# A change to a kernel

A Trainium2 kernel in raw Bass. Each change is traced through the code before it is run; then its result is given, and at the end why.

## The inputs

From the reference program:

~~~python
kernel_name = 'mk_adj_resnorm_d1_adj_512_e4be7f'
_drawn_inputs = setup_inputs
def setup_inputs(seed: int = 0):
    np.random.seed(seed)
    _w = jnp.asarray
    def _rec_inputs():
        import jax
        import jax.numpy as jnp
        _gk = jax.random.key(seed)
        x = 7.22e-05 + 1 * jax.random.normal(jax.random.fold_in(_gk, 1), (16, 1024, 512), jnp.float32)
        _a = jax.random.bernoulli(jax.random.fold_in(_gk, 2), 0.015625, (1024, 1024))
        _a = jnp.logical_or(_a, jnp.swapaxes(_a, -1, -2))
        _a = jnp.logical_or(_a, jnp.eye(1024, dtype=bool))
        _af = _a.astype(jnp.float32)
        adj = _af
        return x, adj
    x, adj = _rec_inputs()
    def _L0_gnn_setup():
        import jax, jax.numpy as jnp
        import numpy as np
        B, N, D = (8, 2048, 512)
        key = jax.random.key(seed)
        k1, k2, k3, k4, k5 = jax.random.split(key, 5)
        neuron_states = jax.random.normal(k1, (B, N, D), dtype=jnp.float32)
        adjacency = jax.random.randint(k2, (N, N), 0, 2).astype(jnp.float32)
        scale = 1.0 / np.sqrt(D)
        Wq = jax.random.normal(k3, (D, D), dtype=jnp.float32) * scale
        Wk = jax.random.normal(k4, (D, D), dtype=jnp.float32) * scale
        Wv = jax.random.normal(k5, (D, D), dtype=jnp.float32) * scale
        return {'neuron_states': neuron_states, 'adjacency': adjacency, 'Wq': Wq, 'Wk': Wk, 'Wv': Wv}
    _L0_gnn_all = _L0_gnn_setup()
    _L0_gnn_in = {k: v for k, v in _L0_gnn_all.items() if k in ('Wq', 'Wk', 'Wv', )}
    del _L0_gnn_all
    return {
        "x": x,
        "adj": adj,
        "L0_gnn_Wq": _L0_gnn_in["Wq"],
        "L0_gnn_Wk": _L0_gnn_in["Wk"],
        "L0_gnn_Wv": _L0_gnn_in["Wv"],
    }
def setup_inputs(seed=0):
    import zlib
    import numpy as np
    out = dict(_drawn_inputs(seed))
    spreads = {}
    factors = {}
    for name, (base, spread) in spreads.items():
        noise = np.random.default_rng([zlib.crc32(name.encode()), seed]).standard_normal(out[name].shape)
        drawn = base * np.exp(spread * noise) if base else spread * noise
        out[name] = jnp.asarray(drawn.astype(out[name].dtype))
    for name, factor in factors.items():
        out[name] = (out[name] * factor).astype(out[name].dtype)
    return out
~~~

## The kernel

This version passes the check below. Parts that the changes do not touch are left out, as marked.

~~~python
from contextlib import ExitStack
import concourse.bass as bass
from concourse import mybir
F32 = mybir.dt.float32
F32R = mybir.dt.float32r
ALU = mybir.AluOpType
ACT = mybir.ActivationFunctionType
AX = mybir.AxisListType
P = 128
BANK = 512
DMA = 16
EPS = 1e-5
X11, X12, X22, S1, S2, S3, S4 = range(7)
B11, B21, B22, T1, T2, T3, T4 = range(7)
LEFT = {1: X11, 2: X12, 3: S4, 4: X22, 5: S1, 6: S2, 7: S3}
RIGHT = {1: B11, 2: B21, 3: B22, 4: T4, 5: T1, 6: T2, 7: T3}
Y_ROUNDS = (1, 5, 2, 6, 4, 7, 3)
S_ROUNDS = (1, 6, 2, 7, 5, 4, 3)
V_ROUNDS = (1, 6, 2, 7, 5, 4, 3)
X_PIECES = (X22, X11, X12, S1, S3, S2, S4)
X_SUMS = (S1, S3, S2, S4)
def adjacency_attention_layernorm(nc, x, xT, adj, wq, wk, wvT, a_kept, w_kept, out):
    B, N, D = x.shape
    KD = D // P
    MT = N // P
    HALVES = N // BANK
    Q = 32
    HT = MT // 2
    assert D == BANK and HALVES == 2 and KD == 4 and MT == 8
    Y_COUNT = 14
    S_COUNT = 28
    V_COUNT = 14
    WSLOTS = 4
    COPIES = (P // Q) ** 2
    SQRING = 2
    CRING = 3
    RRING = 4
    with ExitStack() as ctx:
        def sb(name, shape, dt):
            return ctx.enter_context(nc.sbuf_tensor(name, shape, dt))
        def sem(name):
            return ctx.enter_context(nc.semaphore(name))
# ... lines 43 to 46 left out
        rel = sb("rel", [P, MT, N], F32)
        scr = sb("scr", [P, 6, N], F32)
# ... lines 49 to 52 left out
        block_sums = sb("block_sums", [P, N // Q], F32)
        quad_sums = sb("quad_sums", [P, MT, P // Q], F32)
# ... lines 55 to 61 left out
        banks = ctx.enter_context(nc.psum_tensor("banks", [P, 8, BANK], F32))
        bank = [banks[:, i, :] for i in range(8)]
        wqk_loaded = [sem(f"wqk_loaded{k}") for k in range(KD)]
        wv_loaded = sem("wv_loaded")
        x_loaded = [sem(f"x_loaded{n}") for n in range(2)]
# ... lines 67 to 70 left out
        w_stored = [sem(f"w_stored{i}") for i in range(WSLOTS)]
        a_loaded = sem("a_loaded")
        w_loaded = sem("w_loaded")
        const_set = sem("const_set")
        w_hi_made = sem("w_hi_made")
        w_split = sem("w_split")
        wv_sum = sem("wv_sum")
        wv_hi_made = sem("wv_hi_made")
        wv_split = sem("wv_split")
# ... lines 80 to 82 left out
        a_split = sem("a_split")
        x_hi_made = sem("x_hi_made")
        x_split = sem("x_split")
        x_sum = sem("x_sum")
        y_done = sem("y_done")
        y_p1 = sem("y_p1")
        y_w = sem("y_w")
        y_q = sem("y_q")
# ... lines 91 to 98 left out
        s_done = sem("s_done")
        s_p1 = sem("s_p1")
# ... lines 101 to 125 left out
        blocks_summed = sem("blocks_summed")
        quads_placed = sem("quads_placed")
# ... lines 128 to 144 left out
        adj_slot = {0: 0, 1: 1, 4: 2, 5: 3, 2: 4, 3: 5, 6: 0, 7: 1}
        x_raw = scr[:, 0:4, :]
        def raw_block(n, d):
            return x_raw[:, 2 * d:2 * d + 2, n * BANK:(n + 1) * BANK]
        x21_raw = raw_block(1, 0)
        raw_of = {X11: raw_block(0, 0), X12: raw_block(0, 1), X22: raw_block(1, 1)}
        raw_of.update({S1: raw_of[X22], S3: x21_raw, S2: raw_of[X11], S4: raw_of[X12]})
        x_place = {q: i + 1 for i, q in enumerate(X_PIECES)}
        x_sum_place = {q: i + 1 for i, q in enumerate(X_SUMS)}
        def c11(i):
            return rel[:, i, 0:BANK]
        def c12(i):
            return rel[:, i, BANK:N]
        def c21(i):
            return rel[:, HT + i, 0:BANK]
# ... lines 160 to 177 left out
        V_BLOCKS = ((0, 0), (1, 1), (1, 0), (0, 1))
# ... lines 179 to 184 left out
        def v_count(b, k, i):
            return b * V_COUNT + (2 * V_ROUNDS.index(k) + i + 1)
# ... lines 187 to 195 left out
        ADDED = len(added_order)
        SQUARES = len(square_order)
# ... lines 198 to 201 left out
        w_stage = rel[:, :, :].rearrange("p m (a n) -> p (m a) n", n=BANK)
        wq_raw, wk_raw, a_sums = (w_stage[:, KD * i:KD * (i + 1), :] for i in (0, 2, 3))
        def staged(first):
            return yv[:, first * BANK:(first + KD) * BANK].rearrange("p (i n) -> p i n", n=BANK)
        wq_hi, wq_lo, wk_hi, wk_lo = (staged(first) for first in (0, 8, 12, 22))
        wv_raw = res
        def wv_block(d, e):
            return wv_raw[:, 2 * d:2 * d + 2, e * 2 * P:(e + 1) * 2 * P]
        def wv_sum_block(i):
            return w_stage[:, 8 + 2 * i, :].rearrange("p (d e) -> p d e", d=2)
        wv_raw_of = {B11: wv_block(0, 0), B21: wv_block(1, 0), B22: wv_block(1, 1),
                     T1: wv_sum_block(0), T2: wv_sum_block(1), T3: wv_block(0, 1), T4: wv_block(1, 0)}
        WV_PIECES = (B11, B21, B22, T1, T3, T2, T4)
        WV_SUMS = (T1, T3, T2, T4)
        wv_slot = [squares[:, :, :], square_sum[:, :, :], v_raw[:, 0:2, :], v_raw[:, 2:4, :]]
        w_kept_v = w_kept.rearrange("p (h q n) -> p q h n", h=2, n=BANK)
        def wv_part(i, h):
            return wv_slot[i % WSLOTS][:, h, :].rearrange("p (d e) -> p d e", d=2)
        def w_v(w):
            return w.rearrange("(k p) d -> p k d", p=P)
        A_BANK = 4
        def a_block(d, e):
            return banks[:, A_BANK + 2 * d:A_BANK + 2 * d + 2, e * 2 * P:(e + 1) * 2 * P]
        def a_sum_block(i):
# ... lines 226 to 229 left out
        A_PIECES = (B11, T1, B21, T2, T4, T3, B22)
        A_SUMS = (T1, T3, T2, T4)
        A_HI = (B11, B21, B22, T1, T2, T4, T3)
# ... lines 233 to 235 left out
        def cols(i):
            return slice(i * P, (i + 1) * P)
        block = ctx.enter_context(nc.Block())
        @block.sync
        def _(sp):
            def load_adj(m):
                sp.dma_start(scr[:, adj_slot[m], :], adj_v[:, m, :]).then_inc(adj_loaded[m], DMA)
            def load_x(b):
                for n in (1, 0):
                    rows = slice(n * BANK, (n + 1) * BANK)
                    sp.dma_start(x_raw[:, :, rows], xT_v[b, :, :, rows]).then_inc(x_loaded[n], DMA)
            def load_res(b, t):
                sp.dma_start(res[:, t % RRING, :], x_v[b, :, t, :]).then_inc(res_loaded[t % RRING], DMA)
            for k in range(KD):
                sp.dma_start(wq_raw[:, k, :], w_v(wq)[:, k, :]).then_inc(wqk_loaded[k], DMA)
                sp.dma_start(wk_raw[:, k, :], w_v(wk)[:, k, :]).then_inc(wqk_loaded[k], DMA)
            load_x(0)
            for h in range(2):
                sp.dma_start(wv_raw[:, 2 * h:2 * h + 2, :], w_v(wvT)[:, 2 * h:2 * h + 2, :]).then_inc(wv_loaded, DMA)
            load_adj(2)
            load_adj(3)
            def store_wv(i):
                sp.wait_ge(wv_split, i + 1)
                sp.dma_start(w_kept_v[:, WV_PIECES[i], :, :], wv_slot[i % WSLOTS]).then_inc(w_stored[i % WSLOTS], DMA)
            for i in range(3):
                store_wv(i)
            def store(b, t):
                sp.wait_ge(normed, b * MT + (t + 1))
                sp.dma_start(out_v[b, :, t, :], res[:, t % RRING, :]).then_inc(out_stored[t % RRING], DMA)
            def wait_stored(b, t):
                sp.wait_ge(out_stored[t % RRING], b * (2 * DMA) + (t // RRING + 1) * DMA)
            def batch(b, first, last):
                sp.wait_ge(x_split, b * 7 + 7)
                for m in (0, 1, 4, 5):
                    load_adj(m)
                if first:
                    sp.wait_ge(a_split, 7)
                    sp.dma_start(a_kept, aw[:, :].bitcast(F32)).then_inc(a_stored, DMA)
                    for i in range(3, 7):
                        store_wv(i)
                    for t in range(RRING):
                        load_res(0, t)
                    for i in range(WSLOTS):
                        sp.wait_ge(w_stored[i], 2 * DMA if i < 3 else DMA)
                    sp.wait_ge(a_stored, DMA)
                sp.wait_ge(y_done, b * Y_COUNT + Y_COUNT)
                sp.dma_start(aw[:, :].bitcast(F32), w_kept).then_inc(w_loaded, DMA)
                sp.wait_ge(s_m12, b * HT + 1)
                load_adj(6)
                sp.wait_ge(s_m12, b * HT + 2)
                load_adj(7)
                if not last:
                    sp.wait_ge(s_m21, b * HT + HT)
                    sp.wait_ge(s_m22, b * HT + HT)
                    load_x(b + 1)
                    sp.wait_ge(s_m12, b * HT + HT)
                    load_adj(2)
                    load_adj(3)
                    sp.wait_ge(v_done, b * V_COUNT + V_COUNT)
                    sp.dma_start(aw[:, :].bitcast(F32), a_kept).then_inc(a_loaded, DMA)
                for t in range(MT):
                    store(b, t)
                    if t > 0:
                        wait_stored(b, t - 1)
                        if t - 1 < RRING:
                            load_res(b, t - 1 + RRING)
                        elif not last:
                            load_res(b + 1, t - 1 - RRING)
                wait_stored(b, MT - 1)
                if not last:
                    load_res(b + 1, MT - 1 - RRING)
# ... lines 307 to 311 left out
        def _(pe):
            def product(bank_ap, pairs, first, ready=None):
                on = not first
                for i, ((l_hi, l_lo), (r_hi, r_lo)) in enumerate(pairs):
# ... lines 316 to 318 left out
                    pe.matmul(bank_ap, l_hi, r_lo, start=False, stop=False, skip_group_check=on)
                    mm = pe.matmul(bank_ap, l_lo, r_hi, start=False, stop=i == len(pairs) - 1, skip_group_check=on)
                return mm
            for k in range(KD):
                pe.wait_ge(w_split, 2 * k + 2)
                for j in range(KD):
                    l_hi, l_lo = wq_hi[:, k, cols(j)], wq_lo[:, k, cols(j)]
# ... lines 326 to 331 left out
            def y_products(b):
                pe.wait_ge(a_loaded, b * DMA + DMA)
                for k in Y_ROUNDS:
                    left, right = LEFT[k], RIGHT[k]
                    pe.wait_ge(x_split, b * 7 + x_place[left])
                    pe.wait_ge(a_split, a_place[right])
                    if k == 6:
                        pe.wait_ge(a_sum, a_sum_place[T3])
                    for j in range(2):
                        if k == 1:
# ... lines 342 to 417 left out
            def outputs(b):
                v_order = (4, 5, 6, 7, 0, 1, 2, 3)
                for t in range(MT):
# ... lines 421 to 427 left out
                    product(bank[t],
                            [((chunk_hi[c][:, m, :], chunk_lo[c][:, m, :]), (v_hi[:, m, :], v_lo[:, m, :]))
                             for m in v_order], True, ready).then_inc(o_done, 1)
            def batch(b):
                y_products(b)
                s_products(b, 0)
                s_products(b, 1)
                v_products(b)
                outputs(b)
            with pe.Fori(0, B) as b:
                batch(b)
        @block.scalar
        def _(act):
            def x_piece(b, q):
                if q == X22:
                    act.wait_ge(x_loaded[1], b * DMA + DMA)
                elif q in (X11, X12):
                    act.wait_ge(x_loaded[0], b * DMA + DMA)
                else:
                    act.wait_ge(x_sum, b * 4 + x_sum_place[q])
                act.activation(x_hi[:, q, :, :], raw_of[q], ACT.Copy).then_inc(x_hi_made, 1)
            for k in range(KD):
                act.wait_ge(wqk_loaded[k], 2 * DMA)
                act.activation(wq_hi[:, k, :], wq_raw[:, k, :], ACT.Copy).then_inc(w_hi_made, 1)
                act.activation(wk_hi[:, k, :], wk_raw[:, k, :], ACT.Copy).then_inc(w_hi_made, 1)
            for q in (X22, X11, X12):
                x_piece(0, q)
            def wv_hi_piece(i):
                q = WV_PIECES[i]
                if q in WV_SUMS:
                    act.wait_ge(wv_sum, WV_SUMS.index(q) + 1)
                else:
                    act.wait_ge(wv_loaded, 2 * DMA)
                if i >= WSLOTS:
                    act.wait_ge(w_stored[i - WSLOTS], DMA)
                act.activation(wv_part(i, 0).bitcast(F32R), wv_raw_of[q], ACT.Copy).then_inc(wv_hi_made, 1)
            def a_hi_piece(q):
                if q in A_SUMS:
                    act.wait_ge(a_sum, a_sum_place[q])
                else:
                    act.wait_ge(a_done, 2 if q == B11 else KD)
                act.activation(a_hi[:, q, :, :], a_raw_of[q], ACT.Copy).then_inc(a_hi_made, 1)
            x_piece(0, S1)
            for i in range(3):
                wv_hi_piece(i)
            act.wait_ge(a_done, 2)
            act.activation(a12_raw, a_block(0, 1), ACT.Copy)
            for q in (B11, B21, B22, T1):
                a_hi_piece(q)
            x_piece(0, S3)
            a_hi_piece(T2)
            def y_hi_piece(b, q, j, source):
                act.activation(y_hi[:, q, j, :], source, ACT.Copy).then_inc(y_hi_made[q], 1)
            def y_first(b):
                for j in range(2):
                    act.wait_ge(y_done, y_count(b, 1, j))
                    act.activation(y_p1_raw[j], y_bank["a"][j], ACT.Copy).then_inc(y_p1, 1)
            def y_blocks(b, first):
                for j in range(2):
                    act.wait_ge(y_done, y_count(b, 2, j))
                    act.activation(y_c11_raw[j], y_bank["a"][j], ACT.Copy).then_inc(y_c11, 1)
                    y_hi_piece(b, B11, j, y_bank["a"][j])
                if first:
                    for i in range(3, 7):
                        wv_hi_piece(i)
                for j in range(2):
                    act.wait_ge(y_done, y_count(b, 4, j))
                    y_hi_piece(b, T3, j, y_bank["b"][j])
                for j in range(2):
                    act.wait_ge(y_t2, b * 2 + (j + 1))
                    y_hi_piece(b, T2, j, y_t2_raw[j])
                for j in range(2):
                    act.wait_ge(y_c22, b * 2 + (j + 1))
                    y_hi_piece(b, B22, j, y_b22_raw[j])
                for j in range(2):
                    act.wait_ge(y_c12, b * 2 + (j + 1))
                    y_hi_piece(b, B21, j, y_b21_raw[j])
            def y_t1_block(b, j):
                act.wait_ge(y_t1, b * 2 + (j + 1))
                y_hi_piece(b, T1, j, y_t1_raw[j])
            def y_last_block(b):
                for j in range(2):
                    act.wait_ge(y_t4, b * 2 + (j + 1))
                    y_hi_piece(b, T4, j, y_t4_raw[j])
            def s_copy(b, i):
                act.wait_ge(s_done, s_count(b, 1, i))
                act.activation(c21(i), s_bank[i // 2]["a"][i % 2], ACT.Copy).then_inc(s_p1, 1)
            def square(b, name, i):
                act.wait_ge(masked_sem[name], b * HT + (i + 1))
# ... lines 517 to 524 left out
            def chunk(b, t):
                if t < CRING:
                    act.wait_ge(s_done, b * S_COUNT + S_COUNT)
                    for masked in (s_m11, s_m22, s_m21, s_m12):
                        act.wait_ge(masked, b * HT + HT)
                else:
                    act.wait_ge(o_done, b * MT + (t - CRING + 1))
                act.activation(chunk_hi[t % CRING], rel[:, :, cols(t)], ACT.Copy).then_inc(chunk_hi_made, 1)
            def v_copy(b, i):
                act.wait_ge(v_done, v_count(b, 1, i))
                act.activation(v_p1_raw[i], v_bank["a"][i], ACT.Copy).then_inc(v_p1, 1)
            def v_hi_piece(b, block, i):
                if block == (0, 0):
                    act.wait_ge(v_done, v_count(b, 2, i))
                    source = v_bank["a"][i]
                if block == (1, 1):
                    act.wait_ge(v_c22, b * 2 + (i + 1))
                    source = v_c22_raw[i]
                if block == (1, 0):
                    act.wait_ge(v_c21, b * 2 + (i + 1))
                    source = v_p1_raw[i]
                if block == (0, 1):
                    act.wait_ge(v_c12, b * 2 + (i + 1))
                    source = v_u2_raw[i]
                act.activation(v_block(v_hi, *block, i), pair_of(source), ACT.Copy).then_inc(v_hi_made, 1)
            def batch(b, first, last):
                if not first:
                    y_first(b)
                y_blocks(b, first)
                if first:
                    for i in range(WSLOTS):
                        act.wait_ge(w_stored[i], 2 * DMA if i < 3 else DMA)
                s_copy(b, 0)
                y_t1_block(b, 0)
                s_copy(b, 1)
                y_t1_block(b, 1)
                y_last_block(b)
                for name, i in square_order[0:6]:
                    square(b, name, i)
                s_copy(b, 2)
                s_copy(b, 3)
                for name, i in square_order[6:SQUARES - 1]:
                    square(b, name, i)
                v_copy(b, 0)
                square(b, *square_order[SQUARES - 1])
                v_copy(b, 1)
                chunk(b, 0)
                v_hi_piece(b, (0, 0), 0)
                chunk(b, 1)
                v_hi_piece(b, (0, 0), 1)
                chunk(b, 2)
                for block in V_BLOCKS[1:]:
                    for i in range(2):
                        v_hi_piece(b, block, i)
                for t in range(MT):
                    if not last:
                        for q in {0: (X22,), 1: (X11, X12), 2: (S1,), 3: (S3,), 4: (S2,), 5: (S4,)}.get(t, ()):
                            x_piece(b + 1, q)
                    if t + CRING < MT:
                        chunk(b, t + CRING)
            y_first(0)
            x_piece(0, S2)
            for q in (T4, T3):
                a_hi_piece(q)
            x_piece(0, S4)
            batch(0, True, False)
            with act.Fori(1, B - 1) as b:
                batch(b, False, False)
            batch(B - 1, False, True)
        @block.vector
        def _(dve):
            def x_piece(b, q):
                dve.wait_ge(x_hi_made, b * 7 + x_place[q])
                dve.tensor_tensor(x_lo[:, q, :, :], raw_of[q], x_hi[:, q, :, :].bitcast(F32),
                                  ALU.subtract).then_inc(x_split, 1)
            for k in range(KD):
                dve.wait_ge(w_hi_made, 2 * k + 1)
                dve.tensor_tensor(wq_lo[:, k, :], wq_raw[:, k, :], wq_hi[:, k, :].bitcast(F32),
                                  ALU.subtract).then_inc(w_split, 1)
                dve.wait_ge(w_hi_made, 2 * k + 2)
                dve.tensor_tensor(wk_lo[:, k, :], wk_raw[:, k, :], wk_hi[:, k, :].bitcast(F32),
                                  ALU.subtract).then_inc(w_split, 1)
            for q in (X22, X11, X12):
                x_piece(0, q)
            def a_sum_of(q):
                if q == T1:
                    dve.wait_ge(a_hi_made, a_hi_place[B11])
                    dve.tensor_tensor(a_raw_of[T1], a12_raw, a_block(0, 0), ALU.subtract).then_inc(a_sum, 1)
                if q == T3:
                    dve.wait_ge(a_hi_made, a_hi_place[B22])
                    dve.tensor_tensor(a_raw_of[T3], a_block(1, 1), a12_raw, ALU.subtract).then_inc(a_sum, 1)
                if q == T2:
                    dve.wait_ge(a_sum, a_sum_place[T1])
                    dve.tensor_tensor(a_raw_of[T2], a_block(1, 1), a_raw_of[T1], ALU.subtract).then_inc(a_sum, 1)
                if q == T4:
                    dve.wait_ge(a_sum, a_sum_place[T2])
                    dve.tensor_tensor(a_raw_of[T4], a_raw_of[T2], a_block(1, 0), ALU.subtract).then_inc(a_sum, 1)
            def a_lo_piece(q):
                dve.wait_ge(a_hi_made, a_hi_place[q])
                dve.tensor_tensor(a_lo[:, q, :, :], a_raw_of[q], a_hi[:, q, :, :].bitcast(F32),
                                  ALU.subtract).then_inc(a_split, 1)
            x_piece(0, S1)
            a_sum_of(T1)
            a_lo_piece(B11)
            a_sum_of(T3)
            a_lo_piece(T1)
            a_sum_of(T2)
            a_lo_piece(B21)
            a_sum_of(T4)
            a_lo_piece(T2)
            x_piece(0, S3)
            x_piece(0, S2)
            def y_lo_piece(b, q, j, source):
                dve.wait_ge(y_hi_made[q], b * 2 + (j + 1))
                dve.tensor_tensor(y_lo[:, q, j, :], source, y_hi[:, q, j, :].bitcast(F32),
                                  ALU.subtract).then_inc(y_split[q], 1)
            def y_first(b):
                bb = y_bank["b"]
                for j in range(2):
                    dve.wait_ge(y_p1, b * 2 + (j + 1))
                    dve.wait_ge(y_done, y_count(b, 5, j))
                    dve.tensor_tensor(y_b22_raw[j], bb[j], y_p1_raw[j], ALU.add).then_inc(y_w, 1)
            def y_blocks(b, first):
                a, bb, c = y_bank["a"], y_bank["b"], y_bank["c"]
                for j in range(2):
                    y_lo_piece(b, B11, j, a[j])
                if first:
                    dve.wait_ge(a_split, 7)
                for j in range(2):
                    dve.wait_ge(y_w, b * 2 + (j + 1))
                    dve.wait_ge(y_done, y_count(b, 6, j))
                    dve.tensor_tensor(y_b21_raw[j], c[j], y_b22_raw[j], ALU.add).then_inc(y_q, 1)
                for j in range(2):
                    dve.wait_ge(y_c11, b * 2 + (j + 1))
                    dve.wait_ge(y_hi_made[T3], b * 2 + (j + 1))
                    dve.tensor_tensor(y_t2_raw[j], bb[j], y_c11_raw[j], ALU.add).then_inc(y_t2, 1)
                    y_lo_piece(b, T3, j, bb[j])
                for j in range(2):
                    y_lo_piece(b, T2, j, y_t2_raw[j])
                for j in range(2):
                    dve.wait_ge(y_done, y_count(b, 7, j))
                    dve.tensor_tensor(y_b22_raw[j], c[j], y_b22_raw[j], ALU.add).then_inc(y_c22, 1)
                for j in range(2):
                    dve.wait_ge(y_q, b * 2 + (j + 1))
                    dve.wait_ge(y_done, y_count(b, 3, j))
                    dve.tensor_tensor(y_b21_raw[j], a[j], y_b21_raw[j], ALU.add).then_inc(y_c12, 1)
                for j in range(2):
                    y_lo_piece(b, B21, j, y_b21_raw[j])
# ... lines 673 to 710 left out
            def v_lo_piece(b, block, i, source):
                dve.wait_ge(v_hi_made, b * 8 + (2 * V_BLOCKS.index(block) + i + 1))
                dve.tensor_tensor(v_block(v_lo, *block, i), pair_of(source), v_block(v_hi, *block, i).bitcast(F32),
                                  ALU.subtract).then_inc(v_split, 1)
            def v_sum(b, k, i):
                a, bb, c = (v_bank[n][i] for n in ("a", "b", "c"))
                if k == 6:
                    dve.wait_ge(v_p1, b * 2 + (i + 1))
                    dve.wait_ge(v_done, v_count(b, 6, i))
                    dve.tensor_tensor(v_u2_raw[i], c, v_p1_raw[i], ALU.add).then_inc(v_u2, 1)
                if k == 7:
                    dve.wait_ge(blocks_turned, b * HALVES + (HALVES + HALVES))
                    dve.wait_ge(v_done, v_count(b, 7, i))
                    dve.tensor_tensor(v_c22_raw[i], c, v_p1_raw[i], ALU.add).then_inc(v_r, 1)
                if k == 5:
                    dve.wait_ge(v_r, b * 2 + (i + 1))
                    dve.wait_ge(v_done, v_count(b, 5, i))
                    dve.tensor_tensor(v_c22_raw[i], bb, v_c22_raw[i], ALU.add).then_inc(v_c22, 1)
                if k == 4:
                    dve.wait_ge(v_done, v_count(b, 4, i))
                    dve.tensor_tensor(v_p1_raw[i], c, v_p1_raw[i], ALU.add).then_inc(v_c21, 1)
                if k == 3:
                    dve.wait_ge(v_u2, b * 2 + (i + 1))
                    dve.wait_ge(v_done, v_count(b, 3, i))
                    dve.tensor_tensor(v_u2_raw[i], bb, v_u2_raw[i], ALU.add).then_inc(v_c12, 1)
            def chunk(b, t):
                dve.wait_ge(chunk_hi_made, b * MT + (t + 1))
                dve.tensor_tensor(chunk_lo[t % CRING], rel[:, :, cols(t)], chunk_hi[t % CRING].bitcast(F32),
                                  ALU.subtract).then_inc(chunk_split, 1)
            def turn_squares(b):
                dve.wait_ge(square_added, b * ADDED + (ADDED + SQRING))
                for h in range(HALVES):
                    dve.transpose(squares[:, h, :], square_sum[:, h, :]).then_inc(blocks_turned, 1)
            def norms(b):
                dve.wait_ge(blocks_turned, b * HALVES + (HALVES + HALVES))
                dve.tensor_reduce(block_sums[:, :], squares[:, :, :].rearrange("p h (c q) -> p (h c) q", q=Q),
                                  AX.X, ALU.add).then_inc(blocks_summed, 1)
                dve.wait_ge(blocks_summed, b + 1)
                for to in range(P // Q):
                    for of in range(P // Q):
                        dve.tensor_copy(quad_sums[Q * to:Q * (to + 1), :, of],
                                        block_sums[Q * of:Q * (of + 1), to::P // Q]).then_inc(quads_placed, 1)
                dve.wait_ge(quads_placed, b * COPIES + COPIES)
                dve.tensor_reduce(norm2[:, :], quad_sums[:, :, :], AX.X, ALU.add).then_inc(norm2_made, 1)
            def output(b, t):
                slot = t % RRING
                dve.wait_ge(res_loaded[slot], b * (2 * DMA) + (t // RRING + 1) * DMA)
                dve.wait_ge(rnorm_made, b + 1)
                dve.wait_ge(o_done, b * MT + (t + 1))
                dve.scalar_tensor_tensor(out=res[:, slot, :], in0=bank[t], scalar=rnorm[:, t:t + 1],
                                         in1=res[:, slot, :], op0=ALU.mult, op1=ALU.add).then_inc(o_taken, 1)
                dve.wait_ge(o_taken, b * MT + (t + 1 + MT))
                dve.bn_stats(stats[:, :], res[:, slot, :])
                dve.drain()
                dve.bn_aggr(mean_var[:, :], stats[:, :]).then_inc(mean_var_made, 1)
                dve.wait_ge(mean_var_made, b * MT + (t + 1))
                dve.tensor_scalar(var_eps[:, :], mean_var[:, 1:2], EPS, None, ALU.add).then_inc(var_made, 1)
            def normalise(b, t):
                slot = t % RRING
                dve.wait_ge(rstd_made, b * MT + (t + 1))
                dve.tensor_scalar(res[:, slot, :], res[:, slot, :], mean_var[:, 0:1], rstd[:, 0:1],
                                  ALU.subtract, ALU.mult).then_inc(normed, 1)
            def batch(b, first, last):
                if not first:
                    y_first(b)
                y_blocks(b, first)
                s_blocks(b, 0)
                s_blocks(b, 1)
                v_sum(b, 6, 0)
                v_sum(b, 6, 1)
                chunk(b, 0)
                v_lo_piece(b, (0, 0), 0, v_bank["a"][0])
                v_lo_piece(b, (0, 0), 1, v_bank["a"][1])
                turn_squares(b)
                v_sum(b, 7, 0)
                v_sum(b, 7, 1)
                v_sum(b, 5, 0)
                chunk(b, 1)
                v_sum(b, 5, 1)
                for i in range(2):
                    v_lo_piece(b, (1, 1), i, v_c22_raw[i])
                for i in range(2):
                    v_sum(b, 4, i)
                for i in range(2):
                    v_lo_piece(b, (1, 0), i, v_p1_raw[i])
                for i in range(2):
                    v_sum(b, 3, i)
                for i in range(2):
                    v_lo_piece(b, (0, 1), i, v_u2_raw[i])
                chunk(b, 2)
                norms(b)
                for t in range(MT):
                    if not last:
                        for q in {0: (X22,), 1: (X11, X12), 2: (S1,), 3: (S3,), 4: (S2,), 5: (S4,)}.get(t, ()):
                            x_piece(b + 1, q)
                    output(b, t)
                    if t + CRING < MT:
                        chunk(b, t + CRING)
                    normalise(b, t)
            y_first(0)
            for q in (T4, T3, B22):
                a_lo_piece(q)
            x_piece(0, S4)
            batch(0, True, False)
            with dve.Fori(1, B - 1) as b:
                batch(b, False, False)
            batch(B - 1, False, True)
        @block.gpsimd
        def _(pool):
            pool.memset(minus_half[:, :], -0.5).then_inc(const_set, 1)
            pool.sem_inc(o_taken, MT)
            pool.sem_inc(square_added, SQRING)
            pool.sem_inc(blocks_turned, HALVES)
            pool.sem_inc(a_loaded, DMA)
            pool.wait_ge(const_set, 1)
            def x_sum_of(b, q):
                if q == S1:
                    pool.wait_ge(x_split, b * 7 + x_place[X22])
                    pool.tensor_tensor(raw_of[S1], x21_raw, raw_of[X22], ALU.add).then_inc(x_sum, 1)
                if q == S3:
                    pool.wait_ge(x_sum, b * 4 + x_sum_place[S1])
                    pool.wait_ge(x_loaded[0], b * DMA + DMA)
                    pool.tensor_tensor(raw_of[S3], raw_of[X11], x21_raw, ALU.subtract).then_inc(x_sum, 1)
                if q == S2:
                    pool.wait_ge(x_split, b * 7 + x_place[X11])
                    pool.wait_ge(x_sum, b * 4 + x_sum_place[S3])
                    pool.tensor_tensor(raw_of[S2], raw_of[S1], raw_of[X11], ALU.subtract).then_inc(x_sum, 1)
                if q == S4:
                    pool.wait_ge(x_split, b * 7 + x_place[X12])
                    pool.wait_ge(x_sum, b * 4 + x_sum_place[S2])
                    pool.tensor_tensor(raw_of[S4], raw_of[X12], raw_of[S2], ALU.subtract).then_inc(x_sum, 1)
            for q in X_SUMS:
                x_sum_of(0, q)
            def wv_lo_piece(i):
                pool.wait_ge(wv_hi_made, i + 1)
                pool.tensor_tensor(wv_part(i, 1).bitcast(F32R), wv_raw_of[WV_PIECES[i]], wv_part(i, 0),
                                   ALU.subtract).then_inc(wv_split, 1)
            for i in range(3):
                wv_lo_piece(i)
            pool.tensor_tensor(wv_raw_of[T1], wv_block(0, 1), wv_block(0, 0), ALU.subtract).then_inc(wv_sum, 1)
            pool.wait_ge(wv_sum, 1)
            pool.tensor_tensor(wv_raw_of[T3], wv_block(1, 1), wv_block(0, 1), ALU.subtract).then_inc(wv_sum, 1)
            pool.tensor_tensor(wv_raw_of[T2], wv_block(1, 1), wv_raw_of[T1], ALU.subtract).then_inc(wv_sum, 1)
            pool.wait_ge(wv_sum, 3)
            pool.wait_ge(wv_split, 2)
            pool.tensor_tensor(wv_raw_of[T4], wv_block(1, 0), wv_raw_of[T2], ALU.subtract).then_inc(wv_sum, 1)
            for i in range(3, 7):
                wv_lo_piece(i)
# ... lines 859 to 865 left out
            def y_lo_piece(b, q, j, source):
                pool.wait_ge(y_hi_made[q], b * 2 + (j + 1))
                pool.tensor_tensor(y_lo[:, q, j, :], source, y_hi[:, q, j, :].bitcast(F32),
                                   ALU.subtract).then_inc(y_split[q], 1)
            def y_blocks(b):
                t1_raw(b, 0)
                t1_raw(b, 1)
                y_lo_piece(b, T1, 0, y_t1_raw[0])
                t4_raw(b, 0)
                y_lo_piece(b, T1, 1, y_t1_raw[1])
                t4_raw(b, 1)
                y_lo_piece(b, T4, 0, y_t4_raw[0])
                y_lo_piece(b, T4, 1, y_t4_raw[1])
# ... lines 879 to 882 left out
            def add_square(b, name, i):
# ... lines 884 to 887 left out
                pool.tensor_tensor(square_sum[:, h, :], square_sum[:, h, :], squares[:, n % SQRING, :],
                                   ALU.add).then_inc(square_added, 1)
            def s_blocks(b):
                for name, i in square_order:
                    if name == "m22" and i % 2 == 0:
                        mask22(b, i)
                        mask22(b, i + 1)
                    if (name, i) not in firsts:
                        add_square(b, name, i)
            def power_norm(b):
                pool.wait_ge(norm2_made, b + 1)
                pool.tensor_tensor(rnorm[:, :], norm2[:, :], minus_half[:, :], ALU.pow).then_inc(rnorm_made, 1)
            def power_var(b, t):
                pool.wait_ge(var_made, b * MT + (t + 1))
                pool.tensor_tensor(rstd[:, :], var_eps[:, :], minus_half[:, 0:1], ALU.pow).then_inc(rstd_made, 1)
            def batch(b, last):
                y_blocks(b)
                s_blocks(b)
                power_norm(b)
                if not last:
                    x_sum_of(b + 1, S1)
                    x_sum_of(b + 1, S3)
                power_var(b, 0)
                if not last:
                    x_sum_of(b + 1, S2)
                power_var(b, 1)
                if not last:
                    x_sum_of(b + 1, S4)
                for t in range(2, MT):
                    power_var(b, t)
            with pool.Fori(0, B - 1) as b:
                batch(b, False)
            batch(B - 1, True)
def kernel(x, adj, L0_gnn_Wq, L0_gnn_Wk, L0_gnn_Wv):
# ... lines 922 to 934 left out
    args = [nc.dram_tensor(name, a.shape, mybir.dt.from_np(a.dtype), kind="ExternalInput").ap()
            for name, a in arrays.items()]
    a_kept = nc.dram_tensor("a_kept", (P, 14 * BANK), F32).ap()
    w_kept = nc.dram_tensor("w_kept", (P, 14 * BANK), F32).ap()
    out = nc.dram_tensor("out", x.shape, mybir.dt.from_np(x.dtype), kind="ExternalOutput").ap()
# ... lines 940 to 943 left out
~~~

## The check

Each version is built for the chip and then run in the instruction-level simulator with its race detector on. The run must end, and the outputs must be finite and agree with the reference within bounds. A version can fail by a data race, a semaphore race, a deadlock, NaN or inf, wrong values, a read of memory that it has not written, or a refusal by the build. The simulator fills memory that was never written with NaN and refuses most reads of bytes that still belong to an earlier tile. The race detector takes semaphore waits and drains, with what follows from them, as order. Queue order serves between TensorE's matmuls and transposes, except in the row-tile case below; on another engine it does not order a compute instruction's write after an earlier compute instruction's read, whatever the distance. It also counts as data races, when nothing orders them, two engines on one PSUM bank and 32-partition quadrant, reads included; two matmuls from different row tiles of one tiling mode into one bank and quadrant; and two Pool instructions in which different Q7 cores both read or both write the same 16 partitions, the cores being counted from each operand's start partition. A wait on an engine's compute instruction covers its earlier compute instructions. Most reads of SBUF or PSUM bytes last written under another tensor's name are refused, padding included.

## Change 1, to the kernel above

~~~diff
--- before.py
+++ after.py
@@ -2,6 +2,7 @@
 import concourse.bass as bass
 from concourse import mybir
 F32 = mybir.dt.float32
+BF16 = mybir.dt.bfloat16
 F32R = mybir.dt.float32r
 ALU = mybir.AluOpType
 ACT = mybir.ActivationFunctionType
@@ -17,7 +18,7 @@
 Y_ROUNDS = (1, 5, 2, 6, 4, 7, 3)
 S_ROUNDS = (1, 6, 2, 7, 5, 4, 3)
 V_ROUNDS = (1, 6, 2, 7, 5, 4, 3)
-X_PIECES = (X22, X11, X12, S1, S3, S2, S4)
+X_PIECES = (X22, X11, S1, X12, S3, S2, S4)
 X_SUMS = (S1, S3, S2, S4)
 def adjacency_attention_layernorm(nc, x, xT, adj, wq, wk, wvT, a_kept, w_kept, out):
     B, N, D = x.shape
@@ -31,6 +32,7 @@
     S_COUNT = 28
     V_COUNT = 14
     WSLOTS = 4
+    IDLE_PRODUCTS = 11
     COPIES = (P // Q) ** 2
     SQRING = 2
     CRING = 3
@@ -72,6 +74,7 @@
         a_loaded = sem("a_loaded")
         w_loaded = sem("w_loaded")
         const_set = sem("const_set")
+        zeros_set = sem("zeros_set")
         w_hi_made = sem("w_hi_made")
         w_split = sem("w_split")
         wv_sum = sem("wv_sum")
@@ -84,6 +87,7 @@
         x_hi_made = sem("x_hi_made")
         x_split = sem("x_split")
         x_sum = sem("x_sum")
+        first_sum = {q: sem(f"first_sum{q}") for q in (S1, S2, S3, S4)}
         y_done = sem("y_done")
         y_p1 = sem("y_p1")
         y_w = sem("y_w")
@@ -148,9 +152,10 @@
             return x_raw[:, 2 * d:2 * d + 2, n * BANK:(n + 1) * BANK]
         x21_raw = raw_block(1, 0)
         raw_of = {X11: raw_block(0, 0), X12: raw_block(0, 1), X22: raw_block(1, 1)}
-        raw_of.update({S1: raw_of[X22], S3: x21_raw, S2: raw_of[X11], S4: raw_of[X12]})
+        raw_of.update({S1: raw_of[X22], S3: x21_raw, S2: raw_of[X22], S4: raw_of[X12]})
         x_place = {q: i + 1 for i, q in enumerate(X_PIECES)}
         x_sum_place = {q: i + 1 for i, q in enumerate(X_SUMS)}
+        X_IN_TILE = {0: (X22, X11), 1: (S1,), 2: (X12,), 3: (S3,), 4: (S2,), 5: (S4,)}
         def c11(i):
             return rel[:, i, 0:BANK]
         def c12(i):
@@ -208,7 +213,7 @@
         def wv_block(d, e):
             return wv_raw[:, 2 * d:2 * d + 2, e * 2 * P:(e + 1) * 2 * P]
         def wv_sum_block(i):
-            return w_stage[:, 8 + 2 * i, :].rearrange("p (d e) -> p d e", d=2)
+            return scr[:, adj_slot[2], i * BANK:(i + 1) * BANK].rearrange("p (d e) -> p d e", d=2)
         wv_raw_of = {B11: wv_block(0, 0), B21: wv_block(1, 0), B22: wv_block(1, 1),
                      T1: wv_sum_block(0), T2: wv_sum_block(1), T3: wv_block(0, 1), T4: wv_block(1, 0)}
         WV_PIECES = (B11, B21, B22, T1, T3, T2, T4)
@@ -219,6 +224,7 @@
             return wv_slot[i % WSLOTS][:, h, :].rearrange("p (d e) -> p d e", d=2)
         def w_v(w):
             return w.rearrange("(k p) d -> p k d", p=P)
+        zeros = w_stage[:, KD, :].bitcast(BF16)
         A_BANK = 4
         def a_block(d, e):
             return banks[:, A_BANK + 2 * d:A_BANK + 2 * d + 2, e * 2 * P:(e + 1) * 2 * P]
@@ -252,13 +258,10 @@
             load_x(0)
             for h in range(2):
                 sp.dma_start(wv_raw[:, 2 * h:2 * h + 2, :], w_v(wvT)[:, 2 * h:2 * h + 2, :]).then_inc(wv_loaded, DMA)
-            load_adj(2)
             load_adj(3)
             def store_wv(i):
                 sp.wait_ge(wv_split, i + 1)
                 sp.dma_start(w_kept_v[:, WV_PIECES[i], :, :], wv_slot[i % WSLOTS]).then_inc(w_stored[i % WSLOTS], DMA)
-            for i in range(3):
-                store_wv(i)
             def store(b, t):
                 sp.wait_ge(normed, b * MT + (t + 1))
                 sp.dma_start(out_v[b, :, t, :], res[:, t % RRING, :]).then_inc(out_stored[t % RRING], DMA)
@@ -269,10 +272,11 @@
                 for m in (0, 1, 4, 5):
                     load_adj(m)
                 if first:
+                    for i in range(7):
+                        store_wv(i)
+                    load_adj(2)
                     sp.wait_ge(a_split, 7)
                     sp.dma_start(a_kept, aw[:, :].bitcast(F32)).then_inc(a_stored, DMA)
-                    for i in range(3, 7):
-                        store_wv(i)
                     for t in range(RRING):
                         load_res(0, t)
                     for i in range(WSLOTS):
@@ -319,6 +323,9 @@
                     pe.matmul(bank_ap, l_hi, r_lo, start=False, stop=False, skip_group_check=on)
                     mm = pe.matmul(bank_ap, l_lo, r_hi, start=False, stop=i == len(pairs) - 1, skip_group_check=on)
                 return mm
+            pe.wait_ge(zeros_set, 1)
+            for i in range(IDLE_PRODUCTS):
+                pe.matmul(bank[0], zeros[:, 0:P], zeros[:, 0:BANK], start=True, stop=True)
             for k in range(KD):
                 pe.wait_ge(w_split, 2 * k + 2)
                 for j in range(KD):
@@ -438,11 +445,13 @@
                 batch(b)
         @block.scalar
         def _(act):
-            def x_piece(b, q):
+            def x_piece(b, q, first=False):
                 if q == X22:
                     act.wait_ge(x_loaded[1], b * DMA + DMA)
                 elif q in (X11, X12):
                     act.wait_ge(x_loaded[0], b * DMA + DMA)
+                elif first:
+                    act.wait_ge(first_sum[q], 1)
                 else:
                     act.wait_ge(x_sum, b * 4 + x_sum_place[q])
                 act.activation(x_hi[:, q, :, :], raw_of[q], ACT.Copy).then_inc(x_hi_made, 1)
@@ -450,8 +459,6 @@
                 act.wait_ge(wqk_loaded[k], 2 * DMA)
                 act.activation(wq_hi[:, k, :], wq_raw[:, k, :], ACT.Copy).then_inc(w_hi_made, 1)
                 act.activation(wk_hi[:, k, :], wk_raw[:, k, :], ACT.Copy).then_inc(w_hi_made, 1)
-            for q in (X22, X11, X12):
-                x_piece(0, q)
             def wv_hi_piece(i):
                 q = WV_PIECES[i]
                 if q in WV_SUMS:
@@ -467,14 +474,13 @@
                 else:
                     act.wait_ge(a_done, 2 if q == B11 else KD)
                 act.activation(a_hi[:, q, :, :], a_raw_of[q], ACT.Copy).then_inc(a_hi_made, 1)
-            x_piece(0, S1)
-            for i in range(3):
-                wv_hi_piece(i)
+            for q in (X22, X11, S1):
+                x_piece(0, q, True)
             act.wait_ge(a_done, 2)
             act.activation(a12_raw, a_block(0, 1), ACT.Copy)
             for q in (B11, B21, B22, T1):
                 a_hi_piece(q)
-            x_piece(0, S3)
+            x_piece(0, X12, True)
             a_hi_piece(T2)
             def y_hi_piece(b, q, j, source):
                 act.activation(y_hi[:, q, j, :], source, ACT.Copy).then_inc(y_hi_made[q], 1)
@@ -530,6 +536,12 @@
                 else:
                     act.wait_ge(o_done, b * MT + (t - CRING + 1))
                 act.activation(chunk_hi[t % CRING], rel[:, :, cols(t)], ACT.Copy).then_inc(chunk_hi_made, 1)
+            def place_quads(b):
+                act.wait_ge(blocks_summed, b + 1)
+                for to in range(P // Q):
+                    for of in range(P // Q):
+                        act.activation(quad_sums[Q * to:Q * (to + 1), :, of], block_sums[Q * of:Q * (of + 1), to::P // Q],
+                                       ACT.Copy).then_inc(quads_placed, 1)
             def v_copy(b, i):
                 act.wait_ge(v_done, v_count(b, 1, i))
                 act.activation(v_p1_raw[i], v_bank["a"][i], ACT.Copy).then_inc(v_p1, 1)
@@ -551,14 +563,14 @@
                 if not first:
                     y_first(b)
                 y_blocks(b, first)
-                if first:
-                    for i in range(WSLOTS):
-                        act.wait_ge(w_stored[i], 2 * DMA if i < 3 else DMA)
                 s_copy(b, 0)
                 y_t1_block(b, 0)
                 s_copy(b, 1)
                 y_t1_block(b, 1)
                 y_last_block(b)
+                if first:
+                    for i in range(WSLOTS):
+                        act.wait_ge(w_stored[i], 2 * DMA if i < 3 else DMA)
                 for name, i in square_order[0:6]:
                     square(b, name, i)
                 s_copy(b, 2)
@@ -573,20 +585,27 @@
                 chunk(b, 1)
                 v_hi_piece(b, (0, 0), 1)
                 chunk(b, 2)
+                place_quads(b)
                 for block in V_BLOCKS[1:]:
                     for i in range(2):
                         v_hi_piece(b, block, i)
+                if not last:
+                    for q in X_IN_TILE[0]:
+                        x_piece(b + 1, q)
                 for t in range(MT):
-                    if not last:
-                        for q in {0: (X22,), 1: (X11, X12), 2: (S1,), 3: (S3,), 4: (S2,), 5: (S4,)}.get(t, ()):
-                            x_piece(b + 1, q)
                     if t + CRING < MT:
                         chunk(b, t + CRING)
+                    if not last:
+                        for q in X_IN_TILE.get(t + 1, ()):
+                            x_piece(b + 1, q)
             y_first(0)
-            x_piece(0, S2)
+            x_piece(0, S3, True)
+            x_piece(0, S2, True)
             for q in (T4, T3):
                 a_hi_piece(q)
-            x_piece(0, S4)
+            x_piece(0, S4, True)
+            for i in range(3):
+                wv_hi_piece(i)
             batch(0, True, False)
             with act.Fori(1, B - 1) as b:
                 batch(b, False, False)
@@ -604,8 +623,13 @@
                 dve.wait_ge(w_hi_made, 2 * k + 2)
                 dve.tensor_tensor(wk_lo[:, k, :], wk_raw[:, k, :], wk_hi[:, k, :].bitcast(F32),
                                   ALU.subtract).then_inc(w_split, 1)
-            for q in (X22, X11, X12):
-                x_piece(0, q)
+            def x_first_sum(q):
+                if q == S1:
+                    dve.wait_ge(x_split, x_place[X22])
+                    dve.tensor_tensor(raw_of[S1], x21_raw, raw_of[X22], ALU.add).then_inc(first_sum[S1], 1)
+                if q == S2:
+                    dve.wait_ge(x_split, x_place[S1])
+                    dve.tensor_tensor(raw_of[S2], raw_of[S1], raw_of[X11], ALU.subtract).then_inc(first_sum[S2], 1)
             def a_sum_of(q):
                 if q == T1:
                     dve.wait_ge(a_hi_made, a_hi_place[B11])
@@ -623,17 +647,22 @@
                 dve.wait_ge(a_hi_made, a_hi_place[q])
                 dve.tensor_tensor(a_lo[:, q, :, :], a_raw_of[q], a_hi[:, q, :, :].bitcast(F32),
                                   ALU.subtract).then_inc(a_split, 1)
+            x_piece(0, X22)
+            x_first_sum(S1)
+            x_piece(0, X11)
             x_piece(0, S1)
             a_sum_of(T1)
             a_lo_piece(B11)
+            a_lo_piece(T1)
             a_sum_of(T3)
-            a_lo_piece(T1)
             a_sum_of(T2)
             a_lo_piece(B21)
-            a_sum_of(T4)
+            x_piece(0, X12)
+            x_first_sum(S2)
             a_lo_piece(T2)
             x_piece(0, S3)
             x_piece(0, S2)
+            a_sum_of(T4)
             def y_lo_piece(b, q, j, source):
                 dve.wait_ge(y_hi_made[q], b * 2 + (j + 1))
                 dve.tensor_tensor(y_lo[:, q, j, :], source, y_hi[:, q, j, :].bitcast(F32),
@@ -741,15 +770,11 @@
                 dve.wait_ge(square_added, b * ADDED + (ADDED + SQRING))
                 for h in range(HALVES):
                     dve.transpose(squares[:, h, :], square_sum[:, h, :]).then_inc(blocks_turned, 1)
-            def norms(b):
+            def sum_squares(b):
                 dve.wait_ge(blocks_turned, b * HALVES + (HALVES + HALVES))
                 dve.tensor_reduce(block_sums[:, :], squares[:, :, :].rearrange("p h (c q) -> p (h c) q", q=Q),
                                   AX.X, ALU.add).then_inc(blocks_summed, 1)
-                dve.wait_ge(blocks_summed, b + 1)
-                for to in range(P // Q):
-                    for of in range(P // Q):
-                        dve.tensor_copy(quad_sums[Q * to:Q * (to + 1), :, of],
-                                        block_sums[Q * of:Q * (of + 1), to::P // Q]).then_inc(quads_placed, 1)
+            def norms(b):
                 dve.wait_ge(quads_placed, b * COPIES + COPIES)
                 dve.tensor_reduce(norm2[:, :], quad_sums[:, :, :], AX.X, ALU.add).then_inc(norm2_made, 1)
             def output(b, t):
@@ -782,6 +807,7 @@
                 v_lo_piece(b, (0, 0), 0, v_bank["a"][0])
                 v_lo_piece(b, (0, 0), 1, v_bank["a"][1])
                 turn_squares(b)
+                sum_squares(b)
                 v_sum(b, 7, 0)
                 v_sum(b, 7, 1)
                 v_sum(b, 5, 0)
@@ -789,6 +815,7 @@
                 v_sum(b, 5, 1)
                 for i in range(2):
                     v_lo_piece(b, (1, 1), i, v_c22_raw[i])
+                norms(b)
                 for i in range(2):
                     v_sum(b, 4, i)
                 for i in range(2):
@@ -798,18 +825,21 @@
                 for i in range(2):
                     v_lo_piece(b, (0, 1), i, v_u2_raw[i])
                 chunk(b, 2)
-                norms(b)
                 for t in range(MT):
-                    if not last:
-                        for q in {0: (X22,), 1: (X11, X12), 2: (S1,), 3: (S3,), 4: (S2,), 5: (S4,)}.get(t, ()):
+                    if t == 0 and not last:
+                        for q in X_IN_TILE[0]:
                             x_piece(b + 1, q)
                     output(b, t)
                     if t + CRING < MT:
                         chunk(b, t + CRING)
+                    if not last:
+                        for q in X_IN_TILE.get(t + 1, ()):
+                            x_piece(b + 1, q)
                     normalise(b, t)
             y_first(0)
-            for q in (T4, T3, B22):
+            for q in (T4, T3):
                 a_lo_piece(q)
+            a_lo_piece(B22)
             x_piece(0, S4)
             batch(0, True, False)
             with dve.Fori(1, B - 1) as b:
@@ -817,11 +847,13 @@
             batch(B - 1, False, True)
         @block.gpsimd
         def _(pool):
+            pool.memset(w_stage[:, KD, :], 0.0).then_inc(zeros_set, 1)
             pool.memset(minus_half[:, :], -0.5).then_inc(const_set, 1)
             pool.sem_inc(o_taken, MT)
             pool.sem_inc(square_added, SQRING)
             pool.sem_inc(blocks_turned, HALVES)
             pool.sem_inc(a_loaded, DMA)
+            pool.sem_inc(x_sum, 4)
             pool.wait_ge(const_set, 1)
             def x_sum_of(b, q):
                 if q == S1:
@@ -832,15 +864,19 @@
                     pool.wait_ge(x_loaded[0], b * DMA + DMA)
                     pool.tensor_tensor(raw_of[S3], raw_of[X11], x21_raw, ALU.subtract).then_inc(x_sum, 1)
                 if q == S2:
-                    pool.wait_ge(x_split, b * 7 + x_place[X11])
-                    pool.wait_ge(x_sum, b * 4 + x_sum_place[S3])
+                    pool.wait_ge(x_split, b * 7 + x_place[S1])
                     pool.tensor_tensor(raw_of[S2], raw_of[S1], raw_of[X11], ALU.subtract).then_inc(x_sum, 1)
                 if q == S4:
                     pool.wait_ge(x_split, b * 7 + x_place[X12])
                     pool.wait_ge(x_sum, b * 4 + x_sum_place[S2])
                     pool.tensor_tensor(raw_of[S4], raw_of[X12], raw_of[S2], ALU.subtract).then_inc(x_sum, 1)
-            for q in X_SUMS:
-                x_sum_of(0, q)
+            pool.wait_ge(first_sum[S1], 1)
+            pool.wait_ge(x_loaded[0], DMA)
+            pool.wait_ge(a_split, 1)
+            pool.tensor_tensor(raw_of[S3], raw_of[X11], x21_raw, ALU.subtract).then_inc(first_sum[S3], 1)
+            pool.wait_ge(first_sum[S2], 1)
+            pool.wait_ge(x_split, x_place[X12])
+            pool.tensor_tensor(raw_of[S4], raw_of[X12], raw_of[S2], ALU.subtract).then_inc(first_sum[S4], 1)
             def wv_lo_piece(i):
                 pool.wait_ge(wv_hi_made, i + 1)
                 pool.tensor_tensor(wv_part(i, 1).bitcast(F32R), wv_raw_of[WV_PIECES[i]], wv_part(i, 0),
@@ -904,17 +940,13 @@
                 y_blocks(b)
                 s_blocks(b)
                 power_norm(b)
-                if not last:
-                    x_sum_of(b + 1, S1)
-                    x_sum_of(b + 1, S3)
-                power_var(b, 0)
-                if not last:
-                    x_sum_of(b + 1, S2)
-                power_var(b, 1)
-                if not last:
-                    x_sum_of(b + 1, S4)
-                for t in range(2, MT):
+                sums = {} if last else {-1: (S1,), 0: (S3,), 1: (S2,), 2: (S4,)}
+                for q in sums.get(-1, ()):
+                    x_sum_of(b + 1, q)
+                for t in range(MT):
                     power_var(b, t)
+                    for q in sums.get(t, ()):
+                        x_sum_of(b + 1, q)
             with pool.Fori(0, B - 1) as b:
                 batch(b, False)
             batch(B - 1, True)
~~~

### Trace

1. Hunks in order.
- `BF16` is named.
- `X_PIECES` becomes X22, X11, S1, X12, S3, S2, S4, so `x_place` is 1..7 in that order.
- New: `IDLE_PRODUCTS`, semaphores `zeros_set` and `first_sum` (four), and `X_IN_TILE`.
- `raw_of[S2]` moves from X11's block to X22's, which S1 also holds.
- `wv_sum_block` moves from `w_stage` slots 8 and 10 to `scr` slot 4. `zeros` is `w_stage` slot 4.
- SP: `load_adj(2)` and `store_wv(0..2)` move into `batch(0)`.
- PE: eleven zero matmuls into `bank[0]`.
- ACT: first-batch pieces reordered, `place_quads` added, the `w_stored` waits moved after `y_last_block`, next-batch pieces moved.
- DVE: `x_first_sum`, the a-piece order, `norms` split in two.
- Pool: memset of zeros, `sem_inc(x_sum, 4)`, first S3 and S4, and a new order of sums.

2. `zeros`. `w_stage` has 16 slots of 512 floats. `wq_raw` holds 0..3, `wk_raw` 8..11, `a_sums` 12..15, so slot 4 is outside all three. It is `rel[:, 2, 0:512]`, which is `c11(2)`. Pool writes all 512 floats as `rel`; PE does `wait_ge(zeros_set, 1)`, then reads bf16 columns 0:512 of 1024. Later writers of `c11(2)` use products, which PE finishes after the idle ones. Each matmul has `start=True, stop=True` and writes 512 fp32, one bank. Overwriting bank 0 later is PE against PE at full height, which the check leaves to queue order. Closed.

3. S1 and S2 in one block, first batch. ACT makes X22 from `x_loaded[1]`; DVE splits it (`x_split` 1); `x_first_sum(S1)` waits 1 and overwrites X22. x21 belongs to the same n=1 load, so it has landed. ACT waits `first_sum[S1]`, DVE splits S1 (`x_split` 3). `x_first_sum(S2)` waits 3 and overwrites S1; both readers are finished, and X11 was split at 2. Does Pool's S3 still need S1? No: `raw_of[X11], x21_raw`. It overwrites x21 after `first_sum[S1]`, whose instruction was the reader of x21. S4 waits `first_sum[S2]` and `x_split` 4 before overwriting X12.

4. Later batches. Pool's S2 waits `x_split` b*7+3; the dropped wait on S3 protected X11 only from S2's old destination, and S2 no longer writes there. S4 waits X12 and S2. The counter: four from `sem_inc`, then S1 of batch 1 makes 5, matching `b * 4 + 1`. The Pool order S1, S3, S2, S4 matches `X_SUMS`. The adjacency loads over `x_raw` wait `x_split` b*7+7, which follows every sum through S4. The values also hold: S2 = S1−X11, S4 = X12−S2.

5. Deadlock in the tile loop. ACT: X22, X11, then chunk 3, S1, chunk 4, X12, chunk 5, S3, chunk 6, S2, chunk 7, S4. DVE: X22, X11, output 0, chunk 3, S1, normalise 0, output 1, chunk 4, X12, and so on. Pool gives S1 after `power_norm`, needing only X22's split. S3 follows `power_var(0)`, which output 0 feeds; DVE wants it in tile 2. S2 follows `power_var(1)` and is wanted in tile 3; S4 follows `power_var(2)` and is wanted in tile 4. No cycle. ACT's early X11 overwrites `x_hi` after `v_hi_piece` (0,1), whose `v_c12` comes from the last V round, so V has finished with it.

6. First-batch startup order. ACT: X22, X11, S1, a12, B11, B21, B22, T1, X12, T2, `y_first`, S3, S2, T4, T3, S4, wv 0..2. DVE's S3 split needs ACT past `y_first`, thus y round 1, which needs `x_split` 2 and `a_split` 1; both are earlier on DVE. Round 5 needs S1 (3) and T1 (2); DVE's `y_first` stands after these. DVE's split order B11, T1, B21, T2, T4, T3, B22 is `A_PIECES`; its sums are T1, T3, T2, T4, as `A_SUMS`; ACT's order is `A_HI`. T1's low part waits ACT's T1, which waits `a_sum` 1, already issued.

7. Does the late `a_sum_of(T4)` meet a PE write? It reads banks 6 and 7, and formerly `a_split` 4 covered it before round 6. The `y_bank` assignment is left out. `a_lo_piece(B22)` also follows `y_first`, after only rounds 1 and 5, in both versions; if `a_raw_of[B22]` is `a_block(1, 1)`, those banks cannot be round 6's in a passing kernel. That dict is unseen, so a small risk stays. ACT's reads of banks 6 and 7 end with B22, which DVE awaits before T3.

8. `scr` slot 4. Pool writes T1 and T2 as `[P,2,256]`, matching `wv_block`; loads of x use slots 0..3 and adjacency 3 slot 5. `load_adj(2)` follows `store_wv(6)`, which waits `wv_split` 7; that covers ACT's reads through `wv_hi_made` and Pool's own. Can SP stall? Stores 3..6 need ACT pieces 3..6 in `y_blocks`, after y round 2; piece 4 waits `w_stored[0]` 16, issued earlier on SP. No mask is needed for these. `load_res` over `wv_raw` still follows all splits.

9. Moved `w_stored` waits. They used to precede `s_copy`, whose `c21(0)` and `c21(1)` are `w_stage` slots 8 and 10, the old wv sums. Those sums are now elsewhere. `squares` and `square_sum` are first rewritten by `square`, after the waits. DVE's `s_blocks` is left out; a temporary of its own inside a wv slot is an unseen exposure.

10. `place_quads`. It writes `[32, 8]` from `block_sums[.., to::4]`, 32/4 = 8 columns, all SBUF fp32, with start partitions at multiples of 32. The Trainium skill does not state a ScalarE limit on differing input and output quadrants; its hold and hang rules concern VectorE. `blocks_summed` b+1 follows DVE's `norms(b-1)` read of `quad_sums`, and `sum_squares(b+1)` follows the 16 `quads_placed` waited in `norms(b)`. ACT reaches it before the (1,1) pieces; DVE reaches `sum_squares` before them and waits in `norms` after them. `turn_squares` needs only squares ACT has already issued. No cycle. `rnorm` may be rewritten earlier, but `norm2_made` follows the previous batch's outputs on DVE.

11. `squares` is now read earlier than before, directly after the transpose, guarded by `blocks_turned` b*2+4. `v_sum(7)` keeps its wait. Nothing is exposed.

12. No fault was found. The riskiest new access is S2's in-place overwrite of S1, closed by `dve.wait_ge(x_split, x_place[S1])` and Pool's `x_place[S1]` wait. The residual doubt is the unseen bank map of step 7 and the hidden `s_blocks`. The forecast is a pass.

Verdict before the run: it passes the check (chance of passing: 82 in 100).

### Result

The version passed the check. It also gave the right result on a Trainium2 chip.

## Why change 1 passed

A near version failed with a data race:

~~~text
RaceCondition: Single-core race (core 0)
WRITE(rel) without proper synchronization with prior op READ(rel) which is Pool instruction #17, but this WRITE is only synchronized with Pool instructions through #16.
Prior Instruction I-3001 :  PL TensorTensor wait:S[wv_hi_made]>=4 out=[dt.float32r@v_raw_set+1536:[[2048, 128], [1, 512]]] in=[dt.float32@rel_set+4096:[[8192, 128], [1, 512]], dt.float32@v_raw_set+1024:[[2048, 128], [1, 512]]] op=AluOpType.subtract  update:S[wv_split]++1
[cut]
~~~

From that version to this one:

~~~diff
--- before.py
+++ after.py
@@ -214,5 +214,5 @@
             return wv_raw[:, 2 * d:2 * d + 2, e * 2 * P:(e + 1) * 2 * P]
         def wv_sum_block(i):
-            return w_stage[:, 8 + 2 * i, :].rearrange("p (d e) -> p d e", d=2)
+            return scr[:, adj_slot[2], i * BANK:(i + 1) * BANK].rearrange("p (d e) -> p d e", d=2)
         wv_raw_of = {B11: wv_block(0, 0), B21: wv_block(1, 0), B22: wv_block(1, 1),
                      T1: wv_sum_block(0), T2: wv_sum_block(1), T3: wv_block(0, 1), T4: wv_block(1, 0)}
@@ -259,5 +259,4 @@
             for h in range(2):
                 sp.dma_start(wv_raw[:, 2 * h:2 * h + 2, :], w_v(wvT)[:, 2 * h:2 * h + 2, :]).then_inc(wv_loaded, DMA)
-            load_adj(2)
             load_adj(3)
             def store_wv(i):
@@ -276,4 +275,5 @@
                     for i in range(7):
                         store_wv(i)
+                    load_adj(2)
                     sp.wait_ge(a_split, 7)
                     sp.dma_start(a_kept, aw[:, :].bitcast(F32)).then_inc(a_stored, DMA)
~~~

The place that could most easily break is the home of the Wv sums T1 and T2, because the change moves ScalarE's `w_stored` waits behind `y_last_block`.

In the near version T1 stayed in `w_stage[:, 8 + 2 * i, :]`: slot 8 starts at element 8 × 512 = 4096, the message's `rel_set+4096`, and is `c21(0)`. The prior read is the Pool subtract waiting `wv_hi_made` >= 4, that is `wv_lo_piece(3)`. The writer is cut off; it is likely `s_copy(0, 0)`. ScalarE's T4 piece waits `wv_sum` 4, which covers Pool only through the T4 sum; that is #16, and the read, the next Pool tensor op, is #17. The starting kernel had the `w_stored` waits before `s_copy`: slot 3's store follows `wv_split` 4, so the read was ordered.

The passing version puts both sums in `scr[:, adj_slot[2], ...]`, slot 4. Its next writer, `load_adj(2)`, now follows `store_wv(6)`, whose `sp.wait_ge(wv_split, i + 1)` reaches 7 and covers every Pool read, and ScalarE's through `wv_hi_made`.

The deciding rule, from the check and the message, is that a write on another engine needs a chain of waits, or of drains and waits, to the earlier read.

The trace in hindsight. Steps 8 and 9 decided it: slots 8 and 10 are `c21(0)` and `c21(1)`, the moved waits had guarded them, and `wv_split` 7 guards slot 4.

One slip: step 1 says "a new order of sums"; within `batch`, Pool's order was S1, S3, S2, S4 before and after, as step 4 says, and only their placement among the `power_var` calls changed. Step 12 ranks S2's overwrite of S1 as riskiest; that is also closed, but the near run failed at the Wv sums.

Step 7 (bank map) and step 9 (`s_blocks`) rested on left-out lines, and step 10 lacked a stated ScalarE quadrant rule. The simulator pass and the right chip result settle these doubts for this kernel.

To carry over. When a wait before a write is moved later, find which older reads of those bytes it ordered through its chain, and check that another wait or drain still orders them, or that the data has moved elsewhere and the new home's next writer waits for its last reader.
